# Reordering of ScalarE and TensorE work in the tail phase, in both the run-wise scan loop and the pipelined finale, with one more VectorE wait

A Trainium2 kernel in raw Bass, reviewed for correctness before it was run.

## The reference

~~~python
import numpy as np
import jax
import jax.numpy as jnp
def _softmax(x, axis=-1):
    return jax.nn.softmax(x, axis=axis)
def _gelu(x):
    return jax.nn.gelu(x, approximate=True)
def _silu(x):
    return jax.nn.silu(x)
def _sigmoid(x):
    return jax.nn.sigmoid(x)
def _layernorm(x, axis=-1, eps=1e-05):
    m = jnp.mean(x, axis=axis, keepdims=True)
    v = jnp.var(x, axis=axis, keepdims=True)
    return (x - m) / jnp.sqrt(v + eps)
def _scatter_add(tgt, idx, src, axis=0):
    return tgt.at[idx].add(src)
def _segment_sum(src, seg, n):
    return jax.ops.segment_sum(src, seg, n)
kernel_name = 'mk_gnn_resnorm_d1_gnn_r8_ec00a8'
def setup_inputs(seed: int=0):
    np.random.seed(seed)
    _w = jnp.asarray
    def _rec_inputs():
        import jax
        import jax.numpy as jnp
        _gk = jax.random.key(seed)
        x = -0.000202 + 1 * jax.random.normal(jax.random.fold_in(_gk, 1), (6250, 128), jnp.float32)
        src = jax.random.randint(jax.random.fold_in(_gk, 2), (200000,), 0, 6250, jnp.int32)
        dst = jnp.minimum((6250 * jax.random.uniform(jax.random.fold_in(_gk, 3), (200000,)) ** 2.0).astype(jnp.int32), 49999)
        _o = jnp.argsort(dst, stable=True)
        src = src[_o]
        dst = dst[_o]
        edge_attr_128 = -4.21973e-05 + 0.999841 * jax.random.normal(jax.random.fold_in(_gk, 12), (200000, 128), jnp.float32)
        return (x, src, dst, edge_attr_128)
    x, src, dst, edge_attr_128 = _rec_inputs()
    def _L0_gnn_setup():
        import jax, jax.numpy as jnp
        import numpy as np
        EPS = 1e-05
        def layer_norm(x, g, b):
            m = x.mean(-1, keepdims=True)
            v = ((x - m) ** 2).mean(-1, keepdims=True)
            return (x - m) * jax.lax.rsqrt(v + EPS) * g + b
        H, N, E, F = (8, 6250, 75000, 128)
        D = F // H
        key = jax.random.key(seed)
        ks = jax.random.split(key, 16)
        f32 = jnp.float32
        sF = 1.0 / np.sqrt(F)
        s2D = 1.0 / np.sqrt(2 * D)
        sD = 1.0 / np.sqrt(D)
        inp = {'x_node': jax.random.normal(ks[0], (N, F), f32), 'x_edge': jax.random.normal(ks[1], (E, F), f32), 'src': jax.random.randint(ks[2], (E,), 0, N, jnp.int32), 'dst': jax.random.randint(ks[3], (E,), 0, N, jnp.int32), 'Wq': jax.random.normal(ks[4], (H, F, D), f32) * sF, 'Wk': jax.random.normal(ks[5], (H, F, D), f32) * sF, 'Wv': jax.random.normal(ks[6], (H, F, D), f32) * sF, 'Wke': jax.random.normal(ks[7], (H, F, D), f32) * sF, 'Wve': jax.random.normal(ks[8], (H, F, D), f32) * sF, 'gq': jnp.ones((H, D), f32), 'bq': jnp.zeros((H, D), f32), 'gk': jnp.ones((H, D), f32), 'bk': jnp.zeros((H, D), f32), 'gv': jnp.ones((H, D), f32), 'bv': jnp.zeros((H, D), f32), 'gke': jnp.ones((H, D), f32), 'bke': jnp.zeros((H, D), f32), 'gve': jnp.ones((H, D), f32), 'bve': jnp.zeros((H, D), f32), 'relk_W': jax.random.normal(ks[9], (2 * D, D), f32) * s2D, 'relk_b': jnp.zeros((D,), f32), 'relk_g': jnp.ones((D,), f32), 'relk_beta': jnp.zeros((D,), f32), 'relv_W': jax.random.normal(ks[10], (2 * D, D), f32) * s2D, 'relv_b': jnp.zeros((D,), f32), 'relv_g': jnp.ones((D,), f32), 'relv_beta': jnp.zeros((D,), f32), 'z_W': jax.random.normal(ks[11], (D, D), f32) * sD, 'z_b': jnp.zeros((D,), f32), 'z_g': jnp.ones((D,), f32), 'z_beta': jnp.zeros((D,), f32)}
        return inp
    _L0_gnn_all = _L0_gnn_setup()
    _L0_gnn_in = {k: v for k, v in _L0_gnn_all.items() if k in ('Wq', 'Wk', 'Wv', 'Wke', 'Wve', 'gq', 'bq', 'gk', 'bk', 'gv', 'bv', 'gke', 'bke', 'gve', 'bve', 'relk_W', 'relk_b', 'relk_g', 'relk_beta', 'relv_W', 'relv_b', 'relv_g', 'relv_beta', 'z_W', 'z_b', 'z_g', 'z_beta')}
    del _L0_gnn_all
    return {'x': x, 'src': src, 'dst': dst, 'edge_attr_128': edge_attr_128, 'L0_gnn_Wq': _L0_gnn_in['Wq'], 'L0_gnn_Wk': _L0_gnn_in['Wk'], 'L0_gnn_Wv': _L0_gnn_in['Wv'], 'L0_gnn_Wke': _L0_gnn_in['Wke'], 'L0_gnn_Wve': _L0_gnn_in['Wve'], 'L0_gnn_gq': _L0_gnn_in['gq'], 'L0_gnn_bq': _L0_gnn_in['bq'], 'L0_gnn_gk': _L0_gnn_in['gk'], 'L0_gnn_bk': _L0_gnn_in['bk'], 'L0_gnn_gv': _L0_gnn_in['gv'], 'L0_gnn_bv': _L0_gnn_in['bv'], 'L0_gnn_gke': _L0_gnn_in['gke'], 'L0_gnn_bke': _L0_gnn_in['bke'], 'L0_gnn_gve': _L0_gnn_in['gve'], 'L0_gnn_bve': _L0_gnn_in['bve'], 'L0_gnn_relk_W': _L0_gnn_in['relk_W'], 'L0_gnn_relk_b': _L0_gnn_in['relk_b'], 'L0_gnn_relk_g': _L0_gnn_in['relk_g'], 'L0_gnn_relk_beta': _L0_gnn_in['relk_beta'], 'L0_gnn_relv_W': _L0_gnn_in['relv_W'], 'L0_gnn_relv_b': _L0_gnn_in['relv_b'], 'L0_gnn_relv_g': _L0_gnn_in['relv_g'], 'L0_gnn_relv_beta': _L0_gnn_in['relv_beta'], 'L0_gnn_z_W': _L0_gnn_in['z_W'], 'L0_gnn_z_b': _L0_gnn_in['z_b'], 'L0_gnn_z_g': _L0_gnn_in['z_g'], 'L0_gnn_z_beta': _L0_gnn_in['z_beta']}
def reference(x, src, dst, edge_attr_128, L0_gnn_Wq, L0_gnn_Wk, L0_gnn_Wv, L0_gnn_Wke, L0_gnn_Wve, L0_gnn_gq, L0_gnn_bq, L0_gnn_gk, L0_gnn_bk, L0_gnn_gv, L0_gnn_bv, L0_gnn_gke, L0_gnn_bke, L0_gnn_gve, L0_gnn_bve, L0_gnn_relk_W, L0_gnn_relk_b, L0_gnn_relk_g, L0_gnn_relk_beta, L0_gnn_relv_W, L0_gnn_relv_b, L0_gnn_relv_g, L0_gnn_relv_beta, L0_gnn_z_W, L0_gnn_z_b, L0_gnn_z_g, L0_gnn_z_beta):
    import jax
    import jax.numpy as jnp
    def _L0_gnn_ref(x_node, x_edge, Wq, Wk, Wv, Wke, Wve, gq, bq, gk, bk, gv, bv, gke, bke, gve, bve, relk_W, relk_b, relk_g, relk_beta, relv_W, relv_b, relv_g, relv_beta, z_W, z_b, z_g, z_beta, src, dst):
        import jax, jax.numpy as jnp
        import numpy as np
        EPS = 1e-05
        def layer_norm(x, g, b):
            m = x.mean(-1, keepdims=True)
            v = ((x - m) ** 2).mean(-1, keepdims=True)
            return (x - m) * jax.lax.rsqrt(v + EPS) * g + b
        N = x_node.shape[0]
        q = layer_norm(jnp.einsum('nf,hfd->hnd', x_node, Wq), gq[:, None, :], bq[:, None, :])
        k = layer_norm(jnp.einsum('nf,hfd->hnd', x_node, Wk), gk[:, None, :], bk[:, None, :])
        v = layer_norm(jnp.einsum('nf,hfd->hnd', x_node, Wv), gv[:, None, :], bv[:, None, :])
        ke = layer_norm(jnp.einsum('ef,hfd->hed', x_edge, Wke), gke[:, None, :], bke[:, None, :])
        ve = layer_norm(jnp.einsum('ef,hfd->hed', x_edge, Wve), gve[:, None, :], bve[:, None, :])
        rel_k = layer_norm(jnp.concatenate([ke, k[:, src]], -1) @ relk_W + relk_b, relk_g, relk_beta)
        qk = jnp.sum(q[:, dst] * rel_k, -1) / 4.0
        qkT = qk.T
        m = jax.ops.segment_max(qkT, dst, num_segments=N)
        se = jax.ops.segment_sum(jnp.exp(qkT - m[dst]), dst, num_segments=N)
        lse = jnp.log(se) + m
        rel_v = layer_norm(jnp.concatenate([ve, v[:, src]], -1) @ relv_W + relv_b, relv_g, relv_beta)
        logw = qk - lse.T[:, dst]
        h = jnp.transpose(logw[..., None] * rel_v, (1, 0, 2))
        agg = jax.ops.segment_sum(h, dst, num_segments=N)
        z = jax.nn.relu(agg @ z_W + z_b)
        z = layer_norm(z, z_g, z_beta)
        return z.reshape(N, -1)
    x = _layernorm(x + _L0_gnn_ref(x, edge_attr_128, L0_gnn_Wq, L0_gnn_Wk, L0_gnn_Wv, L0_gnn_Wke, L0_gnn_Wve, L0_gnn_gq, L0_gnn_bq, L0_gnn_gk, L0_gnn_bk, L0_gnn_gv, L0_gnn_bv, L0_gnn_gke, L0_gnn_bke, L0_gnn_gve, L0_gnn_bve, L0_gnn_relk_W, L0_gnn_relk_b, L0_gnn_relk_g, L0_gnn_relk_beta, L0_gnn_relv_W, L0_gnn_relv_b, L0_gnn_relv_g, L0_gnn_relv_beta, L0_gnn_z_W, L0_gnn_z_b, L0_gnn_z_g, L0_gnn_z_beta, src, dst), axis=-1)
    return x
_drawn_inputs = setup_inputs
def setup_inputs(seed=0):
    import zlib
    import numpy as np
    out = dict(_drawn_inputs(seed))
    spreads = {'L0_gnn_gq': (1.0, 0.569),
     'L0_gnn_bq': (0.0, 0.436),
     'L0_gnn_gk': (1.0, 0.6),
     'L0_gnn_bk': (0.0, 0.8),
     'L0_gnn_gv': (1.0, 0.2),
     'L0_gnn_bv': (0.0, 0.1),
     'L0_gnn_gke': (1.0, 0.6),
     'L0_gnn_bke': (0.0, 0.8),
     'L0_gnn_gve': (1.0, 0.2),
     'L0_gnn_bve': (0.0, 0.1),
     'L0_gnn_relk_b': (0.0, 0.8),
     'L0_gnn_relk_g': (1.0, 0.2),
     'L0_gnn_relk_beta': (0.0, 2.0),
     'L0_gnn_relv_b': (0.0, 0.1),
     'L0_gnn_relv_g': (1.0, 0.2),
     'L0_gnn_relv_beta': (0.0, 0.1),
     'L0_gnn_z_b': (0.0, 0.8),
     'L0_gnn_z_g': (1.0, 0.2),
     'L0_gnn_z_beta': (0.0, 0.1)}
    factors = {}
    for name, (base, spread) in spreads.items():
        noise = np.random.default_rng([zlib.crc32(name.encode()), seed]).standard_normal(out[name].shape)
        drawn = base * np.exp(spread * noise) if base else spread * noise
        out[name] = jnp.asarray(drawn.astype(out[name].dtype))
    for name, factor in factors.items():
        out[name] = (out[name] * factor).astype(out[name].dtype)
    return out
~~~

## The kernel before

This version deadlocked:

~~~text
DeadlockException: Deadlock detected!
simulate(): machine quiescent with 52 timeline(s) still parked — deadlock:
  core 0 I-10150: parked on SemWait { wait: SyncWait { sync_type: semaphore, id: 122, ant_name: Some("exp_ready"), wait_mode: sem_ge_imm, wait_value: Some(3), wait_reg: None }, receive_overhead_ns: 11 }
  core 0 I-10966: parked on SemWait { wait: SyncWait { sync_type: semaphore, id: 120, ant_name: Some("minus_max"), wait_mode: sem_ge_imm, wait_value: Some(3), wait_reg: None }, receive_overhead_ns: 8 }
  core 0 I-10968: parked on DeviceAcquire { device: Engine { engine: Activation, component: WAIT_STAGE }, role: OTHER, parts: DeviceParts { mask: 65535, mode: 0 } }
  core 0 I-10970: parked on DeviceAcquire { device: Engine { engine: Activation, component: WAIT_STAGE }, role: OTHER, parts: DeviceParts { mask: 65535, mode: 0 } }
  core 0 I-10972: parked on DeviceAcquire { device: Engine { engine: Activation, component: WAIT_STAGE }, role: OTHER, parts: DeviceParts { mask: 65535, mode: 0 } }
  core 0 I-10974: parked on DeviceAcquire { device: Engine { engine: Activation, component: WAIT_STAGE }, role: OTHER, parts: DeviceParts { mask: 65535, mode: 0 } }
  core 0 I-10976: parked on DeviceAcquire { device: Engine { engine: Activation, component: WAIT_STAGE }, role: OTHER, parts: DeviceParts { mask: 65535, mode: 0 } }
  core 0 I-10978: parked on DeviceAcquire { device: Engine { engine: Activation, component: WAIT_STAGE }, role: OTHER, parts: DeviceParts { mask: 65535, mode: 0 } }
[cut]
~~~

Parts that the change does not touch are left out, as marked.

~~~python
import numpy as np
import concourse.bass as bass
from concourse import mybir
from contextlib import ExitStack
P = 128
N, E, F, H, D = 6250, 200000, 128, 8, 16
C = D - 1
HC = H * C
TILES = 4
GE = TILES * P
GROUPS = -(-E // GE)
KT = -(-E // (P * P))
KF = E // (P * P)
ROWS = KT * P
FULL_T = E // P
REST = FULL_T - KF * P
PART_E = E - FULL_T * P
BLOCKS = -(-N // P)
NODES = BLOCKS * P
LAST = N - (BLOCKS - 1) * P
EPS = 1e-5
AW = 2 * F
CHUNKS = P // H
CT = -(-(-(-E // P)) // CHUNKS)
CE = CT * P
PLACES = CHUNKS * CE
BIG = 1.0e30
FAR = 1000000
OUT_RANK = 256.0
FP = 125
FE = E // FP
ZERO_ROW = GROUPS * GE
SUM_ROWS = ZERO_ROW + P + ROWS
QROWS = N + P
BATCH = 3
BE = BATCH * GE
BATCHES = -(-GROUPS // BATCH)
NW = 3 * HC + F + 2 * HC
UNROLL = 12
PEEL = 24
STORE_LAG = 12
def edge_attention(nc, a, out):
    f32, bf16, i32, u32 = mybir.dt.float32, mybir.dt.bfloat16, mybir.dt.int32, mybir.dt.uint32
    ctx = ExitStack()
    with ctx:
        def sb(name, shape, dt=f32):
            return ctx.enter_context(nc.sbuf_tensor(name, shape, dt))
        def dram(name, shape, dt=f32):
            return nc.dram_tensor(name, shape, dt, kind="Internal").ap()
# ... lines 50 to 61 left out
        banks = ctx.enter_context(nc.psum_tensor("banks", [P, 8, 512], f32))
# ... lines 63 to 77 left out
        def sb_mid(name, shape, dt=f32):
            return mid.enter_context(nc.sbuf_tensor(name, shape, dt))
# ... lines 80 to 100 left out
class Phase:
    def __init__(self, nc):
        self.nc, self.scope, self.sems = nc, ExitStack(), []
    def sb(self, name, shape, dt=mybir.dt.float32):
        return self.scope.enter_context(self.nc.sbuf_tensor(name, shape, dt))
    def sem(self, name):
        self.sems.append(self.nc.alloc_semaphore(name=name))
# ... lines 108 to 112 left out
def prologue(nc, a, t):
    f32, bf16, i32, u32 = mybir.dt.float32, mybir.dt.bfloat16, mybir.dt.int32, mybir.dt.uint32
    ALU, ACT, AX = mybir.AluOpType, mybir.ActivationFunctionType, mybir.AxisListType
# ... lines 116 to 118 left out
    SLOTS = 4
    SETS = -(-BLOCKS // SLOTS)
    TRIPLES = -(-BLOCKS // 3)
# ... lines 122 to 220 left out
    CONSTS, MASKS = 22 + C, 5
    W_LOADS = 5 + 4 + 1 + 2 + 2 + 10 + 3
    with nc.allow_non_contiguous_dma(reason="small weight and index layouts"), nc.Block() as block:
# ... lines 224 to 273 left out
        def _(pool):
# ... lines 275 to 283 left out
            g.memset(tri[:], 1.0).then_inc(s_pool, 1)
            g.memset(t["eps_c"][:], EPS).then_inc(s_pool, 1)
            g.memset(t["one_c"][:], 1.0).then_inc(s_pool, 1)
            g.memset(t["ones_row"][:], 1.0).then_inc(s_pool, 1)
# ... lines 288 to 327 left out
        ALL_MASKS = MASKS + 5
# ... lines 329 to 589 left out
def nodes(nc, a, t):
    f32, bf16, i32, u32 = mybir.dt.float32, mybir.dt.bfloat16, mybir.dt.int32, mybir.dt.uint32
    ALU, ACT, AX = mybir.AluOpType, mybir.ActivationFunctionType, mybir.AxisListType
    PAIRS, FIRST = BLOCKS // 2, 8
# ... lines 594 to 635 left out
    with nc.Block() as block:
# ... lines 637 to 678 left out
        def _(act):
# ... lines 680 to 684 left out
            def body(c, i, loop):
                x = c - 2
                if pair(x, i, loop):
                    n, k, b, nb, rows = pair(x, i, loop)
                    act.wait_ge(s_var, n + 1)
                    if loop or x >= 1:
                        act.wait_ge(s_r, n)
                    nc.scalar.activation(lnv[0:rows, 0:nb, :], var[0:rows, 0:nb, :], ACT.Ln, bias=t["eps_c"][0:rows, 0:1], scale=1.0 / D).then_inc(s_ln, 1)
                    act.wait_ge(s_ln, n + 1)
                    if loop or x >= 2:
                        act.wait_ge(s_u, n - 1)
                        act.wait_ge(s_qs, n - 1)
                    nc.scalar.activation(rstd[0:rows, k, 0:nb, :], lnv[0:rows, 0:nb, :], ACT.Exp, scale=-0.5).then_inc(s_r, 1)
                x = c - 1
                if pair(x, i, loop):
                    n, k, b, nb, rows = pair(x, i, loop)
                    act.wait_ge(s_pr, n + 1)
                    if loop or x >= 1:
                        act.wait_ge(s_var, n)
                    nc.scalar.activation(sq[0:rows, 0:nb, :], first[k][0:rows, 0:nb, 0:3 * HC], ACT.Square).then_inc(s_sq, 1)
                if pair(c, i, loop):
                    n, k, b, nb, rows = pair(c, i, loop)
# ... lines 707 to 749 left out
        def _(dve):
# ... lines 751 to 759 left out
            def body(c, i, loop):
# ... lines 761 to 789 left out
                if pair(x, i, loop):
                    n, k, b, nb, rows = pair(x, i, loop)
                    dve.wait_ge(s_sq, n + 1)
                    if loop or x >= 1:
                        dve.wait_ge(s_ln, n)
                    v.tensor_reduce(out=var[0:rows, 0:nb, :], in_=sq[0:rows, 0:nb, :].rearrange("p b (h c) -> p b h c", c=C),
                                    axis=AX.X, op=ALU.add).then_inc(s_var, 1)
            every(dve, body, 5)
    ph.close()
def edges(nc, a, t):
    f32, bf16, i32, u32 = mybir.dt.float32, mybir.dt.bfloat16, mybir.dt.int32, mybir.dt.uint32
    ALU, ACT, AX = mybir.AluOpType, mybir.ActivationFunctionType, mybir.AxisListType
    table, banks, ident = t["table"], t["banks"], t["ident"]
    ph = Phase(nc)
    sb, sem = ph.sb, ph.sem
    EA, QR, RR, PR, HR, OR, AG, FB, ZR = 4, 6, 3, 6, 6, 6, 4, 4, 3
# ... lines 806 to 826 left out
    qkt = sb("e_qkt", [P, 2, P])
    y_ps, u_ps = banks[:, 0:2, 0:4 * HC], banks[:, 2:4, 0:4 * HC]
    eat_ps, qx_ps, agg_ps, misc = banks[:, 4, :], banks[:, 5, :], banks[:, 6, :], banks[:, 7, :]
    s_ea = [sem(f"ea_loaded{i}") for i in range(EA)]
    s_ft = [sem(f"features_cols_loaded{i}") for i in range(FB)]
# ... lines 832 to 843 left out
    INIT = 4
# ... lines 845 to 863 left out
    with nc.Block() as block:
# ... lines 865 to 1003 left out
        def _(act):
# ... lines 1005 to 1011 left out
            def body(c, i, loop):
# ... lines 1013 to 1027 left out
                if is_group(x, loop):
                    n, k = UNROLL * i + x, x % PR
                    act.wait_ge(s_pt, n + 1)
                    if loop or x >= ZR:
                        act.wait_ge(s_z, n - ZR + 1)
                    nc.scalar.activation(z[:, x % ZR, :, 0:2 * H, 0:C], p[:, k, :, :, :, 0:C].rearrange("p t h k c -> p t (h k) c"), ACT.Square).then_inc(s_psq, 1)
                x = c - 1
                if is_group(x, loop):
                    n = UNROLL * i + x
                    act.wait_ge(s_y, n + 1)
                    if loop or x >= 2:
                        act.wait_ge(s_yv, n - 1)
                    nc.scalar.activation(ysq[:, x % 2, :, :].rearrange("p (b t) c -> p b (t c)", b=2), y_ps, ACT.Square).then_inc(s_ysq, 1)
                x = c - 3
                if is_group(x, loop):
                    n = UNROLL * i + x
                    act.wait_ge(s_yv, n + 1)
                    if loop or x >= 1:
                        act.wait_ge(s_yr, n)
                    nc.scalar.activation(yln[:], yvar[:, x % 2, :, :], ACT.Ln, bias=t["eps_c"][:, 0:1], scale=1.0 / D).then_inc(s_yl, 1)
                x = c - 5
                if is_group(x, loop):
# ... lines 1050 to 1055 left out
                if is_group(x, loop):
                    n = UNROLL * i + x
                    act.wait_ge(s_yl, n + 1)
                    if loop or x >= 2:
                        act.wait_ge(s_p, n - 1)
                    nc.scalar.activation(yr[:, x % 2, :, :], yln[:], ACT.Exp, scale=-0.5).then_inc(s_yr, 1)
                x = c - 7
                if is_group(x, loop):
                    n = UNROLL * i + x
                    act.wait_ge(s_z, n + 1)
                    if loop or x >= 1:
                        act.wait_ge(s_zw, n)
                    nc.scalar.activation(zln[:], zs[:, x % 2, :, 0:2 * H], ACT.Ln, bias=t["eps_c"][:, 0:1], scale=1.0 / D).then_inc(s_zl, 1)
                copy_sums(c - 9, i, loop, 1)
                x = c - 7
                if is_group(x, loop):
                    n = UNROLL * i + x
                    act.wait_ge(s_zl, n + 1)
                    if loop or x >= 2:
                        act.wait_ge(s_qk0, n - 1)
                        act.wait_ge(s_h, n - 1)
                    nc.scalar.activation(zr[:, x % 2, :, :], zln[:, :, 0:2 * H:2], ACT.Exp, scale=-0.5).then_inc(s_zr, 1)
                    nc.scalar.activation(zw[:, x % 2, :, :, 0], zln[:, :, 1:2 * H:2], ACT.Exp, scale=-0.5).then_inc(s_zw, 1)
                x = c - 9
                if is_batch_end(x, loop):
# ... lines 1081 to 1193 left out
def tail(nc, a, t, out):
    f32, bf16, i32, u32 = mybir.dt.float32, mybir.dt.bfloat16, mybir.dt.int32, mybir.dt.uint32
    ALU, ACT, AX = mybir.AluOpType, mybir.ActivationFunctionType, mybir.AxisListType
    ident, rows16, banks, bank = t["ident"], t["rows16"], t["banks"], t["bank"]
    ZG, ZBETA = 1, 2
    NSUB = 14
    SUB = CE // NSUB
    TIL = SUB // P
    HALF_E = SUB // 2
    RS, LR = 4, 2
    PARTS = [(0, 1), (1, 4), (4, 9), (9, NSUB)]
    UNITS, HALF = 2 * KT, KT * P
    SETS = -(-UNITS // 4)
    NBK = 4
    TURNS = -(-BLOCKS // NBK)
    CB = P // CHUNKS
    GROUPS_C = -(-BLOCKS // CB)
    assert CB == H and HALF_E * 2 == SUB and TIL <= 8
    ph = Phase(nc)
    sb, sem = ph.sb, ph.sem
# ... lines 1214 to 1216 left out
    fresh = fresh_room[:].bitcast(bf16)
    ratio = sb("t_ratio", [P, RS, SUB])
    lse_sb = sb("t_lse_sb", [P, LR, TIL, P])
    sums = sb("t_sums", [P, BLOCKS, AW])
# ... lines 1221 to 1229 left out
    thr = sb("t_thr", [P, CHUNKS + 1])
    ge = ratio[:, RS - 1, 0:BLOCKS * (CHUNKS + 1)].rearrange("p (b c) -> p b c", c=CHUNKS + 1)
    oc = sb("t_oc", [P, BLOCKS, CHUNKS])
    ocx = ratio[:, RS - 2, 0:GROUPS_C * CB * CHUNKS].rearrange("p (b c) -> p b c", c=CHUNKS)
    ocxt = sb("t_ocxt", [P, GROUPS_C, P])
    nc_ = sb("t_nc", [P, BLOCKS])
# ... lines 1236 to 1255 left out
    xb, lg, o = ring(3), ring(3), ring(2)
    zc, zn, yc, agt = ring(2), ring(2), ring(2), ring(2)
    lt, a1, ag, zr, zq, y, yq = (blocks4(room(NBK * P)) for _ in range(7))
    small = lambda: room(NBK * H).rearrange("p (b h) -> p b h", h=H)
    la, ld = [small() for _ in range(2)], [small() for _ in range(2)]
    lab, lex, lln, l0, lse = (small() for _ in range(5))
    mean, var, lnv = (small() for _ in range(3))
    r = [small() for _ in range(2)]
    m1, v1, l1 = (room(NBK) for _ in range(3))
    r1 = [room(NBK) for _ in range(2)]
    assert at[0] <= CE
# ... lines 1267 to 1270 left out
    s_ci, s_ct, s_cc, s_cs, s_cb, s_cbc, s_add = (sem("chain_loaded"), sem("chain_T"), sem("chain_T_copied"), sem("chain_summed"),
                                                  sem("chain_back"), sem("chain_back_copied"), sem("chain_added"))
    s_m, s_e, s_d, s_xe, s_xd, s_s, s_ln, s_t, s_lc = (sem("run_max"), sem("minus_max"), sem("max_steps"), sem("exp_ready"),
                                                       sem("ratio_ready"), sem("run_sum"), sem("ln_ready"), sem("lse_T"), sem("lse_copied"))
    s_ls = [sem(f"lse_stored{i}") for i in range(LR)]
# ... lines 1276 to 1281 left out
    s_o = [sem(f"out_stored{i}") for i in range(2)]
    names = ("lt la ld lab lex lln l0 lse a1 ag agt_ps agt z_ps relu mean zc zq var lnv r zn zg xb_ps y m1 yc yq v1 l1 r1 o").split()
    s = {n: sem("fin_" + n) for n in names}
    def turn(n):
# ... lines 1286 to 1290 left out
    with nc.allow_non_contiguous_dma(reason="rows of 512 bytes"), nc.Block() as block:
# ... lines 1292 to 1362 left out
        def _(dve):
# ... lines 1364 to 1394 left out
            def run_sum(k):
                lo, hi = k * SUB, (k + 1) * SUB
                dve.wait_ge(s_xe, k + 1)
                dve.wait_ge(s_xd, k + 1)
                if k >= 1:
                    dve.wait_ge(s_s, k)
                v.tensor_tensor_scan(out=x[:, lo:hi], data0=ratio[:, k % RS, :], data1=x[:, lo:hi],
                                     initial=x[:, lo - 1:lo] if k else 0.0, op0=ALU.mult, op1=ALU.add).then_inc(s_s, 1)
            for k in range(NSUB):
                lo, hi = k * SUB, (k + 1) * SUB
                for part, (a0, _) in enumerate(PARTS):
                    if k == a0:
                        dve.wait_ge(s_x[part], 32)
                if k >= 1:
                    dve.wait_ge(s_m, k)
                v.tensor_tensor_scan(out=m[:, lo + 1:hi + 1], data0=fresh[:, lo:hi], data1=x[:, lo:hi],
                                     initial=m[:, lo:lo + 1] if k else -BIG, op0=ALU.add, op1=ALU.max).then_inc(s_m, 1)
                dve.wait_ge(s_m, k + 1)
                if k >= RS:
                    dve.wait_ge(s_t, k - RS + 1)
                elif k == RS - 2:
                    dve.wait_ge(s_oct, 1)
                link(v.tensor_tensor(out=ratio[:, k % RS, :], in0=m[:, lo:hi], in1=m[:, lo + 1:hi + 1], op=ALU.subtract))
                v.tensor_tensor(out=ratio[:, k % RS, :], in0=ratio[:, k % RS, :], in1=fresh[:, lo:hi], op=ALU.add).then_inc(s_d, 1)
                if k == 4:
                    dve.wait_ge(s_cc, SETS)
# ... lines 1421 to 1451 left out
            v.tensor_copy(out=row[:, 0, :], in_=sc).then_inc(s_sc, 1)
            dve.wait_ge(s_lns, 1)
            v.tensor_tensor(out=of(lin)[:, :, 1:CHUNKS], in0=of(ln_s)[:, :, 0:CHUNKS - 1], in1=of(mc)[:, :, 0:CHUNKS - 1], op=ALU.add).then_inc(s_lin, 1)
            dve.wait_ge(s_lc1, 1)
            v.tensor_tensor(out=b_col[:], in0=same_b[:, :, 0], in1=bank[7][:, 3 * P:3 * P + 1].to_broadcast([P, H]), op=ALU.mult).then_inc(s_bc, 1)
            dve.wait_ge(s_rep, 1)
            v.tensor_tensor(out=bdl[:], in0=same_b[:], in1=bank[7][:, 3 * P + H:3 * P + 2 * H].unsqueeze(1).to_broadcast([P, CB, H]), op=ALU.mult).then_inc(s_bdl, 1)
            dve.wait_ge(s_car, 1)
            dve.wait_ge(s_sg, 16 * BLOCKS)
            hd = lambda ap: ap.rearrange("p b (h d) -> p b h d", d=D)
            hf = lambda ap: ap.rearrange("p b (h d) -> p (b h) d", d=D)
            hc = lambda ap: ap.rearrange("p b (h c) -> p b h c", h=H)
            hs = lambda ap: ap.rearrange("p b (h s d) -> p b h s d", h=H, s=2)
            for c in range(TURNS + 6):
                n = c - 1
                if turn(n):
                    nb, rows = turn(n)
                    rr, bs = slice(0, rows), slice(NBK * n, NBK * n + nb)
                    if n >= 1:
                        dve.wait_ge(s["lse"], n)
                    v.scalar_tensor_tensor(out=l0[rr, 0:nb, :], in0=ld[n % 2][rr, 0:nb, :], scalar=0.0, in1=la[n % 2][rr, 0:nb, :],
                                           op0=ALU.max, op1=ALU.add).then_inc(s["l0"], 1)
                n = c
                if turn(n):
                    nb, rows = turn(n)
                    rr, bs = slice(0, rows), slice(NBK * n, NBK * n + nb)
                    dve.wait_ge(s_lg[n % 3], 16 * NBK * (n // 3) + 16 * nb)
                    if n >= 1:
                        dve.wait_ge(s["la"], n)
                    v.tensor_tensor(out=hc(lt[rr, 0:nb, :]), in0=hc(lg[n % 3][rr, 0:nb, :]),
                                    in1=oc[rr, bs, :].unsqueeze(2).to_broadcast([rows, nb, H, CHUNKS]), op=ALU.mult).then_inc(s["lt"], 1)
                n = c - 3
                if turn(n):
                    nb, rows = turn(n)
                    rr = slice(0, rows)
                    dve.wait_ge(s["zq"], n + 1)
                    if n >= 1:
                        dve.wait_ge(s["lnv"], n)
                    v.tensor_reduce(out=var[rr, 0:nb, :], in_=hd(zq[rr, 0:nb, :]), axis=AX.X, op=ALU.add).then_inc(s["var"], 1)
                n = c - 1
                if turn(n):
                    nb, rows = turn(n)
                    rr = slice(0, rows)
                    dve.wait_ge(s["l0"], n + 1)
                    dve.wait_ge(s["lln"], n + 1)
# ... lines 1497 to 1500 left out
                if turn(n):
                    nb, rows = turn(n)
                    rr = slice(0, rows)
                    dve.wait_ge(s["lt"], n + 1)
                    if n >= 2:
# ... lines 1506 to 1508 left out
                if turn(n):
                    nb, rows = turn(n)
                    rr, bs = slice(0, rows), slice(NBK * n, NBK * n + nb)
                    dve.wait_ge(s["lse"], n + 1)
                    if n >= 1:
# ... lines 1514 to 1517 left out
                if turn(n):
                    nb, rows = turn(n)
                    rr, bs = slice(0, rows), slice(NBK * n, NBK * n + nb)
                    dve.wait_ge(s["la"], n + 1)
                    if n >= 2:
                        dve.wait_ge(s["lab"], n - 1)
                    v.tensor_tensor(out=ld[n % 2][rr, 0:nb, :], in0=bank[6][rr, NBK * H * n:NBK * H * n + nb * H].rearrange("p (b h) -> p b h", h=H),
                                    in1=la[n % 2][rr, 0:nb, :], op=ALU.subtract).then_inc(s["ld"], 1)
                n = c - 2
                if turn(n):
                    nb, rows = turn(n)
                    rr = slice(0, rows)
                    dve.wait_ge(s["relu"], n + 1)
                    if n >= 1:
# ... lines 1532 to 1534 left out
                if turn(n):
                    nb, rows = turn(n)
                    rr, bs = slice(0, rows), slice(NBK * n, NBK * n + nb)
                    dve.wait_ge(s["a1"], n + 1)
                    if n >= 1:
# ... lines 1540 to 1542 left out
                if turn(n):
                    nb, rows = turn(n)
                    rr = slice(0, rows)
                    dve.wait_ge(s["r"], n + 1)
                    if n >= 2:
                        dve.wait_ge(s["y"], n - 1)
                    v.tensor_tensor(out=hd(zn[n % 2][rr, 0:nb, :]), in0=hd(zc[n % 2][rr, 0:nb, :]),
                                    in1=r[n % 2][rr, 0:nb, :].unsqueeze(3).to_broadcast([rows, nb, H, D]), op=ALU.mult).then_inc(s["zn"], 1)
                n = c - 2
                if turn(n):
                    nb, rows = turn(n)
                    rr = slice(0, rows)
                    dve.wait_ge(s["mean"], n + 1)
                    if n >= 2:
                        dve.wait_ge(s["zn"], n - 1)
                        dve.wait_ge(s["zq"], n - 1)
                    v.scalar_tensor_tensor(out=hf(zc[n % 2][rr, 0:nb, :]), in0=mean[rr, 0:nb, :].rearrange("p b h -> p (b h)").unsqueeze(2).to_broadcast([rows, nb * H, D]),
                                           scalar=-1.0 / D, in1=hf(zr[rr, 0:nb, :]), op0=ALU.mult, op1=ALU.add).then_inc(s["zc"], 1)
                n = c - 4
                if turn(n):
                    nb, rows = turn(n)
                    rr = slice(0, rows)
                    dve.wait_ge(s["zn"], n + 1)
                    v.tensor_tensor(out=hf(zn[n % 2][rr, 0:nb, :]), in0=hf(zn[n % 2][rr, 0:nb, :]),
                                    in1=rows16[rr, ZG, :].unsqueeze(1).to_broadcast([rows, nb * H, D]), op=ALU.mult).then_inc(s["zg"], 1)
                n = c - 5
                if turn(n):
                    nb, rows = turn(n)
                    rr = slice(0, rows)
                    dve.wait_ge(s["yq"], n + 1)
                    if n >= 1:
                        dve.wait_ge(s["l1"], n)
                    v.tensor_reduce(out=v1[rr, 0:nb], in_=yq[rr, 0:nb, :], axis=AX.X, op=ALU.add).then_inc(s["v1"], 1)
                n = c - 4
                if turn(n):
                    nb, rows = turn(n)
                    rr = slice(0, rows)
                    dve.wait_ge(s["zg"], n + 1)
                    dve.wait_ge(s["xb_ps"], n + 1)
                    if n >= 1:
                        dve.wait_ge(s["yc"], n)
                    v.tensor_tensor(out=y[rr, 0:nb, :], in0=zn[n % 2][rr, 0:nb, :],
                                    in1=xb_bank[n % 2][rr, 0:nb * F].rearrange("p (b f) -> p b f", f=F), op=ALU.add).then_inc(s["y"], 1)
                    dve.wait_ge(s["y"], n + 1)
                    v.tensor_reduce(out=m1[rr, 0:nb], in_=y[rr, 0:nb, :], axis=AX.X, op=ALU.add).then_inc(s["m1"], 1)
                    dve.wait_ge(s["m1"], n + 1)
                    if n >= 2:
                        dve.wait_ge(s["o"], n - 1)
                        dve.wait_ge(s["yq"], n - 1)
                    v.scalar_tensor_tensor(out=yc[n % 2][rr, 0:nb, :], in0=m1[rr, 0:nb].unsqueeze(2).to_broadcast([rows, nb, F]), scalar=-1.0 / F,
                                           in1=y[rr, 0:nb, :], op0=ALU.mult, op1=ALU.add).then_inc(s["yc"], 1)
        @block.scalar
        def _(act):
            flags = t["fresh_d"].rearrange("(c e) -> c e", e=CE)
            for k, (a0, a1_) in enumerate(PARTS):
                act.dma_start(fresh[:, a0 * SUB:a1_ * SUB], flags[:, a0 * SUB:a1_ * SUB].unsqueeze(0).to_broadcast([H, CHUNKS, (a1_ - a0) * SUB])).then_inc(s_x[k], 16)
                if k == 0:
# ... lines 1600 to 1604 left out
                    act.dma_start(more, t["chain_d"][2, :].partition_broadcast(P)).then_inc(s_ci, 16)
            sc_ = nc.scalar
            act.wait_ge(s_oct, 1)
            sc_.activation(ocxt[:, 0:4, :].rearrange("p g n -> p (g n)"), bank[4][:, 0:4 * P], ACT.Copy).then_inc(s_occ, 1)
            sc_.activation(ocxt[:, 4:GROUPS_C, :].rearrange("p g n -> p (g n)"), bank[5][:, 0:(GROUPS_C - 4) * P], ACT.Copy).then_inc(s_occ, 1)
            def ln_of(k):
                act.wait_ge(s_s, k + 1)
                sc_.activation(ratio[:, k % RS, :], x[:, k * SUB:(k + 1) * SUB], ACT.Ln).then_inc(s_ln, 1)
            def copy_lse(k):
                act.wait_ge(s_t, k + 1)
                if k == 0:
                    act.wait_ge(s_low, 16)
                if k >= LR:
                    act.wait_ge(s_ls[k % LR], 16 * (k // LR))
                sc_.activation(lse_sb[:, k % LR, 0:4, :].rearrange("p t c -> p (t c)"), bank[4][:, 0:4 * P], ACT.Copy).then_inc(s_lc, 1)
                sc_.activation(lse_sb[:, k % LR, 4:TIL, :].rearrange("p t c -> p (t c)"), bank[5][:, 0:(TIL - 4) * P], ACT.Copy).then_inc(s_lc, 1)
            for k in range(NSUB):
                lo, hi = k * SUB, (k + 1) * SUB
                act.wait_ge(s_e, k + 1)
                sc_.activation(x[:, lo:hi].rearrange("p (b e) -> p b e", b=2), banks[:, 2 * (k % 2):2 * (k % 2) + 2, 0:HALF_E], ACT.Exp).then_inc(s_xe, 1)
                act.wait_ge(s_d, k + 1)
                sc_.activation(ratio[:, k % RS, :], ratio[:, k % RS, :], ACT.Exp).then_inc(s_xd, 1)
                if k == 2:
                    for kk in range(SETS):
                        n = min(4, UNITS - 4 * kk)
                        act.wait_ge(s_ct, kk + 1)
                        sc_.activation(xt_t[:, 4 * kk * P:(4 * kk + n) * P], bank[6 + kk % 2][:, 0:n * P], ACT.Copy).then_inc(s_cc, 1)
                if k == 5:
                    for kk in range(SETS):
                        n = min(4, UNITS - 4 * kk) // 2
                        act.wait_ge(s_cb, kk + 1)
                        sc_.activation(back[:, 2 * kk:2 * kk + n, :].rearrange("p k c -> p (k c)"), bank[6 + kk % 2][:, 0:n * AW], ACT.Copy).then_inc(s_cbc, 1)
                if k >= 2:
                    ln_of(k - 2)
                if k >= 3:
                    copy_lse(k - 3)
            act.wait_ge(s_ab, 2)
            sc_.activation(ab, ab, ACT.Exp).then_inc(s_abx, 1)
            ln_of(NSUB - 2)
            copy_lse(NSUB - 3)
            ln_of(NSUB - 1)
            copy_lse(NSUB - 2)
            act.wait_ge(s_sc, 1)
            sc_.activation(ln_s, sc, ACT.Ln).then_inc(s_lns, 1)
            copy_lse(NSUB - 1)
            for c in range(TURNS + 6):
                n = c
                if turn(n):
                    nb, rows = turn(n)
                    rr = slice(0, rows)
                    act.wait_ge(s["ld"], n + 1)
                    if n >= 1:
                        act.wait_ge(s["lex"], n)
                    sc_.activation(lab[rr, 0:nb, :], ld[n % 2][rr, 0:nb, :], ACT.Abs).then_inc(s["lab"], 1)
                n = c - 2
                if turn(n):
                    nb, rows = turn(n)
                    rr = slice(0, rows)
                    act.wait_ge(s["z_ps"], n + 1)
                    if n >= 1:
                        act.wait_ge(s["zc"], n)
                    sc_.activation(zr[rr, 0:nb, :], bank[1 + n % 2][rr, 0:nb * F].rearrange("p (b f) -> p b f", f=F), ACT.Relu).then_inc(s["relu"], 1)
                n = c
                if turn(n):
                    nb, rows = turn(n)
                    rr = slice(0, rows)
                    act.wait_ge(s["lab"], n + 1)
                    if n >= 1:
                        act.wait_ge(s["lln"], n)
                    sc_.activation(lex[rr, 0:nb, :], lab[rr, 0:nb, :], ACT.Exp, scale=-1.0).then_inc(s["lex"], 1)
                n = c - 4
                if turn(n):
                    nb, rows = turn(n)
                    rr = slice(0, rows)
                    act.wait_ge(s["var"], n + 1)
                    if n >= 1:
                        act.wait_ge(s["r"], n)
                    sc_.activation(lnv[rr, 0:nb, :], var[rr, 0:nb, :], ACT.Ln, bias=t["eps_c"][rr, 0:1], scale=1.0 / D).then_inc(s["lnv"], 1)
                n = c
                if turn(n):
                    nb, rows = turn(n)
                    rr = slice(0, rows)
                    act.wait_ge(s["lex"], n + 1)
                    if n >= 1:
                        act.wait_ge(s["lse"], n)
                    sc_.activation(lln[rr, 0:nb, :], lex[rr, 0:nb, :], ACT.Ln, bias=t["one_c"][rr, 0:1], scale=1.0).then_inc(s["lln"], 1)
                n = c - 4
                if turn(n):
                    nb, rows = turn(n)
                    rr = slice(0, rows)
                    act.wait_ge(s["lnv"], n + 1)
                    if n >= 2:
                        act.wait_ge(s["zn"], n - 1)
                    sc_.activation(r[n % 2][rr, 0:nb, :], lnv[rr, 0:nb, :], ACT.Exp, scale=-0.5).then_inc(s["r"], 1)
                n = c - 1
                if turn(n):
                    nb, rows = turn(n)
                    rr = slice(0, rows)
                    act.wait_ge(s["agt_ps"], n + 1)
                    if n >= 2:
                        act.wait_ge(s["z_ps"], n - 1)
                    sc_.activation(agt[n % 2][:, 0:nb, rr], bank[0][:, 0:nb * P].rearrange("p (b n) -> p b n", n=P)[:, :, rr], ACT.Copy).then_inc(s["agt"], 1)
                n = c - 2
                if turn(n):
                    nb, rows = turn(n)
                    rr = slice(0, rows)
                    act.wait_ge(s["zc"], n + 1)
                    if n >= 1:
                        act.wait_ge(s["var"], n)
                    sc_.activation(zq[rr, 0:nb, :], zc[n % 2][rr, 0:nb, :], ACT.Square).then_inc(s["zq"], 1)
                n = c - 6
                if turn(n):
                    nb, rows = turn(n)
                    rr = slice(0, rows)
                    act.wait_ge(s["v1"], n + 1)
                    if n >= 1:
                        act.wait_ge(s["r1"], n)
                    sc_.activation(l1[rr, 0:nb], v1[rr, 0:nb], ACT.Ln, bias=t["eps_c"][rr, 0:1], scale=1.0 / F).then_inc(s["l1"], 1)
                    act.wait_ge(s["l1"], n + 1)
                    if n >= 2:
                        act.wait_ge(s["o"], n - 1)
                    sc_.activation(r1[n % 2][rr, 0:nb], l1[rr, 0:nb], ACT.Exp, scale=-0.5).then_inc(s["r1"], 1)
                n = c - 4
                if turn(n):
                    nb, rows = turn(n)
                    rr = slice(0, rows)
                    act.wait_ge(s["yc"], n + 1)
                    if n >= 1:
                        act.wait_ge(s["v1"], n)
                    sc_.activation(yq[rr, 0:nb, :], yc[n % 2][rr, 0:nb, :], ACT.Square).then_inc(s["yq"], 1)
                n = c - 6
                if turn(n):
                    nb, rows = turn(n)
                    rr = slice(0, rows)
                    act.wait_ge(s["r1"], n + 1)
                    if n >= 2:
                        act.wait_ge(s_o[n % 2], 16 * (n // 2))
                    for b in range(nb):
                        last = sc_.activation(o[n % 2][rr, b, :], yc[n % 2][rr, b, :], ACT.Copy, scale=r1[n % 2][rr, b:b + 1])
                    last.then_inc(s["o"], 1)
        @block.tensor
        def _(pe):
            pe.wait_ge(s_oc, 1)
            for gq in range(GROUPS_C):
                at_ = bank[4][:, gq * P:(gq + 1) * P] if gq < 4 else bank[5][:, (gq - 4) * P:(gq - 3) * P]
                last = nc.tensor.transpose(at_, ocx[:, gq * CB:(gq + 1) * CB, :].rearrange("p b c -> p (b c)"), ident[:])
            last.then_inc(s_oct, 1)
            def lse_rows(k):
                pe.wait_ge(s_ln, k + 1)
                if k >= 1:
                    pe.wait_ge(s_lc, 2 * k)
                else:
                    pe.wait_ge(s_occ, 2)
                for j in range(TIL):
                    at_ = bank[4][:, j * P:(j + 1) * P] if j < 4 else bank[5][:, (j - 4) * P:(j - 3) * P]
                    nc.tensor.matmul(at_, ratio[:, k % RS, j * P:(j + 1) * P], ident[:], start=True, stop=False)
                    last = nc.tensor.matmul(at_, m[:, 1 + k * SUB + j * P:1 + k * SUB + (j + 1) * P], ident[:], start=False, stop=True)
                last.then_inc(s_t, 1)
            for k in range(NSUB):
                lo, hi = k * SUB, (k + 1) * SUB
                pe.wait_ge(s_m, k + 1)
                if k >= 2:
                    pe.wait_ge(s_xe, k - 1)
                for half in range(2):
                    e0 = lo + half * HALF_E
                    at_ = bank[2 * (k % 2) + half][:, 0:HALF_E]
                    nc.tensor.matmul(at_, ident[:], x[:, e0:e0 + HALF_E], start=True, stop=False)
                    last = nc.tensor.matmul(at_, nident[:], m[:, e0 + 1:e0 + 1 + HALF_E], start=False, stop=True)
                last.then_inc(s_e, 1)
                if k == 1:
                    pe.wait_ge(s_ci, 16 * (KT + 1))
                    for kk in range(SETS):
                        if kk >= 2:
                            pe.wait_ge(s_cc, kk - 1)
                        for j in range(min(4, UNITS - 4 * kk)):
                            half, tile = divmod(4 * kk + j, KT)
                            last = nc.tensor.transpose(bank[6 + kk % 2][:, j * P:(j + 1) * P], firsts[:, tile, half * P:(half + 1) * P], ident[:])
                        last.then_inc(s_ct, 1)
                if k == 4:
                    pe.wait_ge(s_cs, 2)
                    pe.wait_ge(s_cc, SETS)
                    for kk in range(SETS):
                        if kk >= 2:
                            pe.wait_ge(s_cbc, kk - 1)
                        for j in range(min(4, UNITS - 4 * kk)):
                            tile, half = divmod(4 * kk + j, 2)
                            src = half * HALF + tile * P
                            last = nc.tensor.transpose(bank[6 + kk % 2][:, j * P:(j + 1) * P], st_t[:, src:src + P], ident[:])
                        last.then_inc(s_cb, 1)
                if k >= 3:
                    lse_rows(k - 3)
            pe.wait_ge(s_end, 1)
            pe.wait_ge(s_cbc, SETS)
            nc.tensor.transpose(bank[7][0:1, 0:P], ends[:, 0:1], ident[:])
            nc.tensor.transpose(bank[7][0:1, P:2 * P], ends[:, 1:2], ident[:]).then_inc(s_tp, 1)
            lse_rows(NSUB - 3)
            lse_rows(NSUB - 2)
            pe.wait_ge(s_end, 2)
            pe.wait_ge(s_ab, 2)
            nc.tensor.transpose(bank[7][0:1, 2 * P:3 * P], ends[:, 2:3], ident[:]).then_inc(s_tp, 1)
            lse_rows(NSUB - 1)
            pe.wait_ge(s_lin, 1)
            nc.tensor.matmul(bank[7][:, 3 * P:3 * P + 1], lin[0:1, :], t["one_c"][0:1, 0:1], start=True, stop=True).then_inc(s_lc1, 1)
            pe.wait_ge(s_bc, 1)
            nc.tensor.matmul(bank[7][:, 3 * P + H:3 * P + 2 * H], same_c[:].rearrange("p b c -> p (b c)"), b_col[:], start=True, stop=True).then_inc(s_rep, 1)
            pe.wait_ge(s_bdl, 1)
            for gq in range(GROUPS_C):
                last = nc.tensor.matmul(bank[6][:, gq * CB * H:(gq + 1) * CB * H], ocxt[:, gq, :], bdl[:].rearrange("p b h -> p (b h)"), start=True, stop=True)
            last.then_inc(s_car, 1)
            pe.wait_ge(s_xe, NSUB)
            for c in range(TURNS + 4):
                n = c - 1
                if turn(n):
                    nb, rows = turn(n)
                    rr = slice(0, rows)
                    pe.wait_ge(s["ag"], n + 1)
                    if n >= 1:
# ... lines 1822 to 1833 left out
                if turn(n):
                    nb, rows = turn(n)
                    rr = slice(0, rows)
                    pe.wait_ge(s_xl[n % 3], 16 * (n // 3 + 1))
                    if n >= 2:
# ... lines 1839 to 1844 left out
_WEIGHTS = ["Wq", "Wk", "Wv", "Wke", "Wve", "gq", "bq", "gk", "bk", "gv", "bv", "gke", "bke", "gve", "bve",
            "relk_W", "relk_b", "relk_g", "relk_beta", "relv_W", "relv_b", "relv_g", "relv_beta", "z_W", "z_b", "z_g", "z_beta"]
def kernel(**inputs):
# ... lines 1848 to 1853 left out
    for short, name in names.items():
        arr = np.ascontiguousarray(inputs[name])
        arrays["in_" + short] = arr
        aps[short] = nc.dram_tensor("in_" + short, arr.shape, mybir.dt.from_np(arr.dtype), kind="ExternalInput").ap()
    out = nc.dram_tensor("out_0", (N, F), mybir.dt.float32, kind="ExternalOutput").ap()
# ... lines 1859 to 1862 left out
~~~

## The change

The tail runs a segmented max/sum scan over 14 sub-ranges, transposes the log-sum-exp rows back, and finishes each set of four node blocks in a software pipeline across DVE, ACT and PE. The change places the ACT evacuations of the chain transposes ahead of that trip's exponentials, and issues the PE `lse_rows` before the second chain transpose. In the finale, `lnv` and `r` move to the head of each ACT trip and `yq` to its end, so that each engine's program order follows the order in which the others consume results. DVE also waits for its own `ld` before forming `l0`.

~~~diff
--- before.py
+++ after.py
@@ -1466,8 +1466,9 @@
                 n = c - 1
                 if turn(n):
                     nb, rows = turn(n)
                     rr, bs = slice(0, rows), slice(NBK * n, NBK * n + nb)
+                    dve.wait_ge(s["ld"], n + 1)
                     if n >= 1:
                         dve.wait_ge(s["lse"], n)
                     v.scalar_tensor_tensor(out=l0[rr, 0:nb, :], in0=ld[n % 2][rr, 0:nb, :], scalar=0.0, in1=la[n % 2][rr, 0:nb, :],
                                            op0=ALU.max, op1=ALU.add).then_inc(s["l0"], 1)
@@ -1619,12 +1620,8 @@
                 sc_.activation(lse_sb[:, k % LR, 0:4, :].rearrange("p t c -> p (t c)"), bank[4][:, 0:4 * P], ACT.Copy).then_inc(s_lc, 1)
                 sc_.activation(lse_sb[:, k % LR, 4:TIL, :].rearrange("p t c -> p (t c)"), bank[5][:, 0:(TIL - 4) * P], ACT.Copy).then_inc(s_lc, 1)
             for k in range(NSUB):
                 lo, hi = k * SUB, (k + 1) * SUB
-                act.wait_ge(s_e, k + 1)
-                sc_.activation(x[:, lo:hi].rearrange("p (b e) -> p b e", b=2), banks[:, 2 * (k % 2):2 * (k % 2) + 2, 0:HALF_E], ACT.Exp).then_inc(s_xe, 1)
-                act.wait_ge(s_d, k + 1)
-                sc_.activation(ratio[:, k % RS, :], ratio[:, k % RS, :], ACT.Exp).then_inc(s_xd, 1)
                 if k == 2:
                     for kk in range(SETS):
                         n = min(4, UNITS - 4 * kk)
                         act.wait_ge(s_ct, kk + 1)
@@ -1633,8 +1630,12 @@
                     for kk in range(SETS):
                         n = min(4, UNITS - 4 * kk) // 2
                         act.wait_ge(s_cb, kk + 1)
                         sc_.activation(back[:, 2 * kk:2 * kk + n, :].rearrange("p k c -> p (k c)"), bank[6 + kk % 2][:, 0:n * AW], ACT.Copy).then_inc(s_cbc, 1)
+                act.wait_ge(s_e, k + 1)
+                sc_.activation(x[:, lo:hi].rearrange("p (b e) -> p b e", b=2), banks[:, 2 * (k % 2):2 * (k % 2) + 2, 0:HALF_E], ACT.Exp).then_inc(s_xe, 1)
+                act.wait_ge(s_d, k + 1)
+                sc_.activation(ratio[:, k % RS, :], ratio[:, k % RS, :], ACT.Exp).then_inc(s_xd, 1)
                 if k >= 2:
                     ln_of(k - 2)
                 if k >= 3:
                     copy_lse(k - 3)
@@ -1647,8 +1648,24 @@
             act.wait_ge(s_sc, 1)
             sc_.activation(ln_s, sc, ACT.Ln).then_inc(s_lns, 1)
             copy_lse(NSUB - 1)
             for c in range(TURNS + 6):
+                n = c - 4
+                if turn(n):
+                    nb, rows = turn(n)
+                    rr = slice(0, rows)
+                    act.wait_ge(s["var"], n + 1)
+                    if n >= 1:
+                        act.wait_ge(s["r"], n)
+                    sc_.activation(lnv[rr, 0:nb, :], var[rr, 0:nb, :], ACT.Ln, bias=t["eps_c"][rr, 0:1], scale=1.0 / D).then_inc(s["lnv"], 1)
+                n = c - 4
+                if turn(n):
+                    nb, rows = turn(n)
+                    rr = slice(0, rows)
+                    act.wait_ge(s["lnv"], n + 1)
+                    if n >= 2:
+                        act.wait_ge(s["zn"], n - 1)
+                    sc_.activation(r[n % 2][rr, 0:nb, :], lnv[rr, 0:nb, :], ACT.Exp, scale=-0.5).then_inc(s["r"], 1)
                 n = c
                 if turn(n):
                     nb, rows = turn(n)
                     rr = slice(0, rows)
@@ -1671,32 +1688,16 @@
                     act.wait_ge(s["lab"], n + 1)
                     if n >= 1:
                         act.wait_ge(s["lln"], n)
                     sc_.activation(lex[rr, 0:nb, :], lab[rr, 0:nb, :], ACT.Exp, scale=-1.0).then_inc(s["lex"], 1)
-                n = c - 4
-                if turn(n):
-                    nb, rows = turn(n)
-                    rr = slice(0, rows)
-                    act.wait_ge(s["var"], n + 1)
-                    if n >= 1:
-                        act.wait_ge(s["r"], n)
-                    sc_.activation(lnv[rr, 0:nb, :], var[rr, 0:nb, :], ACT.Ln, bias=t["eps_c"][rr, 0:1], scale=1.0 / D).then_inc(s["lnv"], 1)
                 n = c
                 if turn(n):
                     nb, rows = turn(n)
                     rr = slice(0, rows)
                     act.wait_ge(s["lex"], n + 1)
                     if n >= 1:
                         act.wait_ge(s["lse"], n)
                     sc_.activation(lln[rr, 0:nb, :], lex[rr, 0:nb, :], ACT.Ln, bias=t["one_c"][rr, 0:1], scale=1.0).then_inc(s["lln"], 1)
-                n = c - 4
-                if turn(n):
-                    nb, rows = turn(n)
-                    rr = slice(0, rows)
-                    act.wait_ge(s["lnv"], n + 1)
-                    if n >= 2:
-                        act.wait_ge(s["zn"], n - 1)
-                    sc_.activation(r[n % 2][rr, 0:nb, :], lnv[rr, 0:nb, :], ACT.Exp, scale=-0.5).then_inc(s["r"], 1)
                 n = c - 1
                 if turn(n):
                     nb, rows = turn(n)
                     rr = slice(0, rows)
@@ -1723,16 +1724,8 @@
                     act.wait_ge(s["l1"], n + 1)
                     if n >= 2:
                         act.wait_ge(s["o"], n - 1)
                     sc_.activation(r1[n % 2][rr, 0:nb], l1[rr, 0:nb], ACT.Exp, scale=-0.5).then_inc(s["r1"], 1)
-                n = c - 4
-                if turn(n):
-                    nb, rows = turn(n)
-                    rr = slice(0, rows)
-                    act.wait_ge(s["yc"], n + 1)
-                    if n >= 1:
-                        act.wait_ge(s["v1"], n)
-                    sc_.activation(yq[rr, 0:nb, :], yc[n % 2][rr, 0:nb, :], ACT.Square).then_inc(s["yq"], 1)
                 n = c - 6
                 if turn(n):
                     nb, rows = turn(n)
                     rr = slice(0, rows)
@@ -1741,8 +1734,16 @@
                         act.wait_ge(s_o[n % 2], 16 * (n // 2))
                     for b in range(nb):
                         last = sc_.activation(o[n % 2][rr, b, :], yc[n % 2][rr, b, :], ACT.Copy, scale=r1[n % 2][rr, b:b + 1])
                     last.then_inc(s["o"], 1)
+                n = c - 4
+                if turn(n):
+                    nb, rows = turn(n)
+                    rr = slice(0, rows)
+                    act.wait_ge(s["yc"], n + 1)
+                    if n >= 1:
+                        act.wait_ge(s["v1"], n)
+                    sc_.activation(yq[rr, 0:nb, :], yc[n % 2][rr, 0:nb, :], ACT.Square).then_inc(s["yq"], 1)
         @block.tensor
         def _(pe):
             pe.wait_ge(s_oc, 1)
             for gq in range(GROUPS_C):
@@ -1779,8 +1780,10 @@
                         for j in range(min(4, UNITS - 4 * kk)):
                             half, tile = divmod(4 * kk + j, KT)
                             last = nc.tensor.transpose(bank[6 + kk % 2][:, j * P:(j + 1) * P], firsts[:, tile, half * P:(half + 1) * P], ident[:])
                         last.then_inc(s_ct, 1)
+                if k >= 3:
+                    lse_rows(k - 3)
                 if k == 4:
                     pe.wait_ge(s_cs, 2)
                     pe.wait_ge(s_cc, SETS)
                     for kk in range(SETS):
@@ -1790,10 +1793,8 @@
                             tile, half = divmod(4 * kk + j, 2)
                             src = half * HALF + tile * P
                             last = nc.tensor.transpose(bank[6 + kk % 2][:, j * P:(j + 1) * P], st_t[:, src:src + P], ident[:])
                         last.then_inc(s_cb, 1)
-                if k >= 3:
-                    lse_rows(k - 3)
             pe.wait_ge(s_end, 1)
             pe.wait_ge(s_cbc, SETS)
             nc.tensor.transpose(bank[7][0:1, 0:P], ends[:, 0:1], ident[:])
             nc.tensor.transpose(bank[7][0:1, P:2 * P], ends[:, 1:2], ident[:]).then_inc(s_tp, 1)
~~~

## The check

The check is the build for the chip, then a run in the instruction-level simulator with its race detector on. The run must end, and the outputs must be finite and agree with the reference within bounds. The ways it can end:

A. it passes
B. a data race: two accesses to the same memory (SBUF, PSUM or DRAM) that nothing orders, a PSUM bank conflict among them
C. a semaphore race: a wait that different increments can meet, or an increment or clear that is not ordered with a wait and can change what the wait sees
D. deadlock or hang: instructions wait on each other for ever, whether the build finds the cycle, the simulator stops, or the run times out
E. NaN or inf turns up in an output or on the way
F. wrong values: finite, but they differ from the reference by more than the check allows
G. a read of memory that was never written or still holds another tile's data, or an access out of bounds
H. the build refuses the kernel: no space, an operand or instruction that the hardware rules do not allow, or a check of the builder such as low-precision accumulation
I. the chip stops the program with an error

## The review, before the run

Constants: KT=13, UNITS=26, SETS=7, SUB=896, TIL=7, HALF_E=448, TURNS=13.

**The reported cycle.** At k=1 PE fills seven sets over banks 6 and 7, and from kk=2 waits `s_cc, kk - 1`. ACT produced `s_cc` at k=2 only after `act.wait_ge(s_e, 3)`, and PE issues that `s_e` after its k=1 block. The copies now come before that wait. They need only `s_ct`, so PE leaves k=1.

**Second chain, PE k=4 and ACT k=5.**
- PE set 2 needs `s_cbc` 1, which comes from the start of ACT k=5.
- ACT must first finish k=4, where `copy_lse(1)` needs `s_t` 2.
- `lse_rows(1)` now precedes the PE block. It needs `s_ln` 2 and `s_lc` 2, both from ACT k=3.
- `s_cs` 2 needs DVE k=4, which needs `s_t` 1 (PE k=3) and `s_cc` 7. No cycle remains.
- `run_sum` is called in omitted lines. The earlier stall on `exp_ready` 3 fits a lag of one trip. With it, `ln_of(2)` gets `s_s` 3 from DVE k=3.

**End of the scan.** `ln_of(12)`, `copy_lse(11)`, `ln_of(13)`, `copy_lse(12)` on ACT match `lse_rows(11..13)` on PE. `lse_rows(13)` needs `s_lc` 26, from `copy_lse(12)`, which precedes the `s_sc` wait.

**Finale, trip c.**
- DVE `var(c-3)` needs `lnv(c-4)`, now first on ACT. It needs `var(c-4)` from the previous trip.
- `lab(c)` needs `ld(c)`, which follows `var(c-3)` on DVE. The old order closed a loop here and the new one does not.
- `lln(c)` needs `lse(c-1)`, which needs `lln(c-1)`. This is safe.
- `zq(c-2)` needs `zc(c-2)`, which follows `zn(c-4)` and so needs `r(c-4)`, already issued.
- `v1(c-5)` needs `l1(c-6)`, which needs `v1(c-6)`. This is safe.
- `yc(c-4)` needs `o(c-6)`, now ahead of `yq(c-4)`. This loop is also removed.
- The new `dve.wait_ge(s["ld"], n + 1)` at n=c-1 names an `ld` that must be issued in trip c-1, because `lab(c)` and `la(c)` fix its place. It closes a same-engine read-after-write. The Trainium skill's VectorE page says the drain does not make such a read safe.

**Buffers.**
- Ratio slots: `s_d`, `s_xd`, `s_s`, `s_ln`, `s_t` and the wait inside `link` chain the writers and readers. Slot 2 also waits `s_oct`.
- Banks 0–3 in the scan: PE at k waits `s_xe, k - 1`, so the exp of k-2 is done.
- Banks 4 and 5: `s_occ` 2, then `s_lc, 2 * k`.
- Banks 6 and 7: alternating sets under `s_cc` and `s_cbc`; the second use waits `s_cc, SETS`. The skill's PSUM page calls overlapping access by two engines to one bank and quadrant a collision; these waits prevent it.
- Single finale buffers `lnv`, `lex`, `lln`, `zq`, `yq`, `l1` wait for the previous reader. The rings `r`, `zc`, `zn`, `yc`, `r1`, `o` wait for n-2. The moves drop none of these waits.
- `xt_t` and `back` are written earlier, but still after `s_ct` and `s_cb`. No visible line aliases them to a buffer ordered by `s_e`.

**Counts and shapes.** In the finale each semaphore in `s` rises by one per trip. `s_lc` is two per sub-range, matching `2 * k`. The last turn has one block of 106 rows. Bank 6 carries 448 columns and a full turn 512, within a bank. Arithmetic is unchanged.

**Least trusted place.** The PE finale is partly omitted. `relu(c-2)` feeds `mean(c-2)`, which precedes `ag(c-1)` on DVE. So `z_ps(c-2)` must be issued before `agt_ps(c-1)`. If PE issued z one trip later, the run would stall at c=2. The omitted gap fits z being issued beside `agt_ps` for the same n. The SP and Pool prefetch order and the aliases in `room` are also unseen.

Chances: A 0.64, B 0.10, C 0.02, D 0.15, E 0.02, F 0.04, G 0.02, H 0.01, I 0.00.

Forecast: A

## The result

The version passed the check.

## Why

**The scan loop, first cycle: a shown run decides it.** In the earlier version, ACT in trip k=2 first reached `act.wait_ge(s_e, k + 1)`, a wait for 3. The `s_cc` copies came later in that trip. PE in trip k=1 had given `s_e` its second increment and then entered the `k == 1` block. From kk=2 that block waits on `pe.wait_ge(s_cc, kk - 1)`, and the third `s_e` comes only in PE trip k=2. So ACT waited for PE's later trip, and PE waited for ACT's later copies.

The tool text shows ACT's half: "minus_max" parked at 3, with Activation entries queued behind it. The wait on "exp_ready" for 3 fits `run_sum(2)`. PE's wait is not in the printed part of the message and follows from the code. Now the copies precede the `s_e` wait and need only `s_ct`.

**Second chain transpose.** In the earlier version, the PE trip k=4 block came before `lse_rows(1)`, and from kk=2 it waits for `s_cbc`. ACT gives `s_cbc` in trip k=5, after trip k=4's `copy_lse(1)`, which waits for the second `s_t` from `lse_rows(1)`. Moving `lse_rows(k - 3)` ahead of the block removes this loop. It needs `s_ln` 2 and `s_lc` 2, and ACT gives both in trip k=3. The copies at k=5 also had to move: left after `s_e` 6, they would wait for PE trip k=5, which lies behind the same block. Each of these moves alone: not run.

**Finale.** Two more loops in the earlier order follow from the code. The earlier run stopped before reaching them, so neither was run.
- At c=4, ACT placed `lab(4)` before `lnv(0)`. DVE placed `var(1)`, which waits for `lnv(0)`, before `ld(4)`, which `lab(4)` needs. Now `lnv` is first on ACT.
- At c=6, ACT placed `yq(2)` before `o(0)`. DVE's `yc(2)` waits for `o(0)`, and `yq(2)` waits for `yc(2)`. Now `o` comes first.

**Reuse of memory.**
- Banks 0 to 3: `pe.wait_ge(s_xe, k - 1)` holds PE until the exponential two trips back has read them.
- Banks 4 and 5: `pe.wait_ge(s_lc, 2 * k)` matches two increments per sub-range. Waiting for `k` alone would let PE overwrite rows still being copied.
- Banks 6 and 7: `kk - 1` guards the alternating sets, and `pe.wait_ge(s_cc, SETS)` guards the second use.
- Ratio slots: `dve.wait_ge(s_t, k - RS + 1)` holds DVE until PE has read the slot four trips back.

**The added wait.** `dve.wait_ge(s["ld"], n + 1)` orders `l0` after the DVE write it reads. Had `ld(n)` been issued after that wait, DVE would have stopped on itself. The run ended, so it is not.

**Not settled.** The PE finale, the SP and Pool code and the aliases made by `room` are partly left out. The pass shows that they fit in this run. It does not show which line orders them. Whether the race detector would report `l0` without the new wait: not run.

## On a chip

The Trainium skill's page "ScalarE: Activation LUTs" gives a measured error for Exp of up to 165 ULP on inputs in [1,2) and a computed one of up to 187 ULP over [-10,10], and this tail passes its sums through Exp and Ln several times. No run on a chip is shown.

## The review in hindsight

The forecast was right. The deciding step was rebuilding the reported stop with numbers and then going on past it: "`lse_rows(1)` now precedes the PE block" for the second chain, and the two finale loops through `lnv` and `o`. Stopping at the printed cycle would have left at least three more loops unchecked.

One step was looser than it sounded. "The earlier stall on `exp_ready` 3 fits a lag of one trip" is true, but a `run_sum(k)` called in its own trip k also stops at 3. A lag of two does not fit: DVE trip k=4 would stop first on `dve.wait_ge(s_t, k - RS + 1)`. The message therefore leaves two placements open. The conclusion survives either one, since `s_s` reaches 3 by DVE trip k=3 in both.

Keeping 0.15 on D for the omitted PE finale was fair, as no printed line closed it.

## What to carry to other kernels

When a deadlock is repaired by reordering one engine's program, write the order of every engine around the change with trip numbers. Then look for further cycles behind the first, because the earlier run can stop at the first and show none of the later ones. In a software pipeline, check for each wait on another engine that neither the awaited work nor anything the other engine issues before it depends on the waiter or on what follows the waiter. The trip number alone does not decide this: here PE trip k=1 waits for copies that ACT issues in trip k=2. After a move, check again that each buffer's last reader still holds back its next writer.
